# A change to a kernel

A Trainium2 kernel in raw Bass. Each change is traced through the code before it is run; then its result is given, and at the end why.

## The inputs

From the reference program:

~~~python
kernel_name = 'mk_audio_tower_d1_tok_audfeat512_r4_853c15'
~~~

The reference program's inputs, by name, type and shape:

~~~text
x: float32 [8, 64, 1000]
L0_tok_W1: float32 [202, 808]
L0_tok_b1: float32 [808]
L0_tok_W2: float32 [808, 128]
L0_tok_b2: float32 [128]
L0_attn_A: float32 [32, 32]
L0_attn_B: float32 [32, 128]
L0_attn_C: float32 [128, 32]
L0_attn_D: float32 [128]
L0_attn_log_dt: float32 [128]
L0_attn_W_out: float32 [128, 128]
L0_attn_b_out: float32 [128]
L0_ffn_Wuz: float32 [256, 128]
L0_ffn_buz: float32 [256]
L0_ffn_Wwz: float32 [256, 256]
L0_ffn_bwz: float32 [256]
L0_ffn_Wur: float32 [256, 128]
L0_ffn_bur: float32 [256]
L0_ffn_Wwr: float32 [256, 256]
L0_ffn_bwr: float32 [256]
L0_ffn_Wu: float32 [256, 128]
L0_ffn_bu: float32 [256]
L0_ffn_Ww: float32 [256, 256]
L0_ffn_bw: float32 [256]
L0_ffn_Wo: float32 [128, 256]
L0_ffn_bo: float32 [128]
~~~

## The kernel

This version passes the check below. Parts that the changes do not touch are left out, as marked.

~~~python
from contextlib import ExitStack
import concourse.bass as bass
from concourse import mybir
ALU = mybir.AluOpType
ACT = mybir.ActivationFunctionType
F32 = mybir.dt.float32
BF16 = mybir.dt.bfloat16
F16 = mybir.dt.float16
U32 = mybir.dt.uint32
AX = mybir.AxisListType.X
HALF_PI = 1.5707963267948966
TINY = 1e-30
TINY_POWER = 1e-34
# ... lines 14 to 21 left out
W_SCALE = 2.0 ** 8
H_SCALE = 2.0 ** 14
G_SCALE = W_SCALE * H_SCALE
W_CLAMP = 60000.0
OUT_AT, NORM_AT, TRANSPOSE_AT, LOGIT_AT, GATES_AT = 2, 4, 5, 6, 7
def audio_tower(nc, x, W1, b1, W2, b2, A, Bm, C, D, log_dt, W_out, b_out,
                Wuz, buz, Wwz, bwz, Wur, bur, Wwr, bwr, Wu, bu, Ww, bw, Wo, bo, dft, out):
    NB, NC, LEN = x.shape
    KP = dft.shape[0]
    PATCH = 2 * KP
    NS = LEN // PATCH
    NF = PATCH // 2 + 1
    T = NC * NS
    NT = T * NB
    HID = W1.shape[1]
    DM = W2.shape[1]
    N = A.shape[0]
    H = Wwz.shape[0]
    KH = H // 128
    CH = 16
    CT = CH * NB
    NCH = T // CH
    MC = -(-HID // 128)
    ML = HID - 128 * (MC - 1)
    NP = 4
    CP = NC // NP
    PT = CP * NS * NB
    HT = PT // 2
    QS = (-(-PT // CT) + 1) // 2, (PT // CT) // 2
    NG = 2 * NP
    GM = QS[0] * CT
    S0 = -(-NS // 2)
    assert CT == 128 and DM == 128 and KH == 2 and CP * NB == 128 and PT % CT == 0 and HT <= 512 and H == 256
    with ExitStack() as ctx:
        def sb(name, shape, dt=F32):
            return ctx.enter_context(nc.sbuf_tensor(name, shape, dt))
        def sem(name):
            return ctx.enter_context(nc.semaphore(name))
        x_sb = sb("x_sb", [128, NP, LEN])
        dft_sb = sb("dft_sb", [KP, 2, 2, NF])
        ident = sb("ident", [128, 128])
        ident_bf = sb("ident_bf", [128, 128], BF16)
        patT = sb("patT", [KP, 2, PT])
        magT = sb("magT", [NF, NT])
        angT = sb("angT", [NF, NT])
        absre = sb("absre", [NF, PT])
        imag = sb("imag", [NF, NP, PT])
        absim = sb("absim", [NF, NP, PT])
        neghalf = sb("neghalf", [NF, NP, PT])
        re2 = sb("re2", [NF, PT])
        im2 = sb("im2", [NF, PT])
        power = sb("power", [NF, PT])
        denom = sb("denom", [NF, PT])
        rdenom = sb("rdenom", [NF, PT])
        expo_ln = sb("expo_ln", [128, QS[0]])
# ... lines 77 to 82 stand in the diff
        vec_rows = sb("vec_rows", [1, 3, DM])
        ones_row = sb("ones_row", [1, 128])
        ones_sq = sb("ones_sq", [N, N])
        b2_bc = sb("b2_bc", [128, DM])
        bout_bc = sb("bout_bc", [128, DM])
        bo_bc = sb("bo_bc", [128, DM])
# ... lines 89 to 98 left out
        Wout_sb = sb("Wout_sb", [128, DM])
        WoutT = sb("WoutT", [128, DM])
        WDT = sb("WDT", [128, DM])
        C_sb = sb("C_sb", [DM, N])
        WCT = sb("WCT", [N, DM])
        Dcol = sb("Dcol", [DM, 1])
        A_sb = sb("A_sb", [N, N])
        AT = sb("AT", [N, N])
        B_sb = sb("B_sb", [N, DM])
        dtrow = sb("dtrow", [1, DM])
        dtsum = sb("dtsum", [1, 1])
        dtcol = sb("dtcol", [128, 1])
# ... lines 111 to 113 left out
        sqsum = sb("sqsum", [N, 1])
        scale0 = sb("scale0", [N, 1])
# ... lines 116 to 139 left out
        gin = sb("gin", [128, CH, 3, KH * NB])
        gparts = sb("gparts", [128, 3, CH, 3, KH * NB], BF16)
        gres = sb("gres", [128, CH // 2, KH * NB])
        SW = KH * NB
# ... lines 144 to 154 left out
        hchunk = sb("hchunk", [128, KH, CH, NB])
        logit = sb("logit", [128, DM])
        tanh_o = sb("tanh_o", [128, DM])
        sig_o = sb("sig_o", [128, DM])
        res = sb("res", [128, DM])
# ... lines 160 to 167 stand in the diff
        ps_s = [bank(0, N, CT // 2), bank(3, N, CT // 2)]
        ps_p = bank(2, 128, CT)
        ps_x = [bank(1, 128, CT), ps_p]
        ps_o = bank(7, 128, DM)
        x_in = [sem(f"x_in{g}") for g in range(NP)]
        dft_in = sem("dft_in")
        tok_in = sem("tok_in")
        rows_in = sem("rows_in")
        ssm_in = sem("ssm_in")
        gru_in = sem("gru_in")
        consts = sem("consts")
# ... lines 179 to 185 left out
        absre_done = sem("absre_done")
        rden_done = sem("rden_done")
        fold_done = sem("fold_done")
        re_read = sem("re_read")
        im_read = sem("im_read")
        re2_im2 = sem("re2_im2")
        absim_done = sem("absim_done")
        power_done = sem("power_done")
        mag_done = sem("mag_done")
        den_done = sem("den_done")
        tang_done = sem("tang_done")
        atan_done = sem("atan_done")
        sign_done = sem("sign_done")
        ang_done = sem("ang_done")
        su_act = sem("su_act")
        su_dve = sem("su_dve")
        su_pool = sem("su_pool")
        su_pe = sem("su_pe")
        sq_psum = sem("sq_psum")
# ... lines 205 to 259 left out
        logit_done = sem("logit_done")
        tanho_done = sem("tanho_done")
        sigo_done = sem("sigo_done")
        res_done = sem("res_done")
# ... lines 264 to 269 stand in the diff
        def group(n):
            return PT * (n // 2) + (n % 2) * GM, QS[n % 2]
        def msize(m):
            return 128 if m < MC - 1 else ML
        def gate_cols(m):
            return slice(m * NB, (m + 1) * NB)
        HALVES = 2 * NEWTON
        SLOTS, taken = {}, EARLY
        for n in range(NG):
            for m in range(MC):
# ... lines 280 to 284 left out
        for n in (NG - 2, NG - 1):
            for m in range(MC):
                for slot in range(2):
                    if (n, m) >= (NG - 2, SCAN_PIECE) and scanned < CH + SCAN_AHEAD:
                        SCANS[n, m, slot] = scanned
                        scanned += 1
        assert taken == HALVES and (NG - 2, SCAN_PIECE - 1, 0) not in SLOTS
        def newton_bank(i):
            at = [key[0] for key, j in SLOTS.items() if j == i]
            b = 2 if at and (at[0] % 2 or at[0] >= NG - 2) else 7
            return bank(b, N, N), bank(b, N, 2 * N)
        OUT_T = out.rearrange("b t d -> t b d")
        def scan(v, dst):
            return v.tensor_tensor_scan(out=dst, data0=coef[:].rearrange("p s i -> p (s i)"),
                                        data1=addend[:].rearrange("p s i -> p (s i)"), initial=0.0,
                                        op0=ALU.mult, op1=ALU.add)
        block = ctx.enter_context(nc.Block())
# ... lines 302 to 310 stand in the diff
                load(g)
            sp.dma_start(W1_sb[:], W1.rearrange("(k p) h -> p k h", p=NF)).then_inc(tok_in, 16)
            sp.dma_start(W2_sb[:, 0:MC - 1, :],
                         W2[0:128 * (MC - 1), :].rearrange("(m p) d -> p m d", p=128)).then_inc(tok_in, 16)
            sp.dma_start(W2_sb[0:ML, MC - 1, :], W2[128 * (MC - 1):HID, :]).then_inc(tok_in, 16)
            for g, (w, u) in enumerate(((Wwr, Wur), (Wwz, Wuz), (Ww, Wu))):
                sp.dma_start(wnat[:, g, :, :], w.rearrange("(m p) k -> p m k", p=128)).then_inc(gru_in, 16)
                sp.dma_start(wunat[:, g, :, :], u.rearrange("(m p) k -> p m k", p=128)).then_inc(gru_in, 16)
            sp.dma_start(wonat[:], Wo).then_inc(gru_in, 16)
            def store(c):
                sp.wait_ge(res_done, c + 1)
                sp.dma_start(OUT_T[bass.ds(c * CH, CH)], res[:]).then_inc(out_dma, 16)
            with sp.Fori(0, NCH) as c:
                store(c)
            sp.wait_ge(out_dma, 16 * NCH)
        @block.gpsimd
        def _(pool):
            pool.memset(ident[:], 0.0).then_inc(su_pool, 1)
            pool.memset(bias_rows[:], 0.0).then_inc(su_pool, 1)
# ... lines 330 to 343 stand in the diff
            for z in (XY[:].rearrange("p a n -> p (a n)"), Dn[:], negMT[:], AbarT[:], states[:]):
                pool.memset(z, 0.0).then_inc(consts, 1)
            pool.memset(coef[:].rearrange("p a n -> p (a n)"), 0.0).then_inc(consts, 1)
            pool.memset(addend[:].rearrange("p a n -> p (a n)"), 0.0).then_inc(consts, 1)
            pool.memset(hseq[:].rearrange("p a b n -> p (a b n)"), 0.0).then_inc(consts, 1)
            pool.memset(h_hi[:].rearrange("p a n -> p (a n)"), 0.0).then_inc(consts, 1)
            pool.memset(h_lo[:], 0.0).then_inc(consts, 1)
            pool.wait_ge(consts, 1)
# ... lines 352 to 365 stand in the diff
                pool.wait_ge(wT_done, g + 1)
                pool.tensor_scalar(part[0], src, W_CLAMP, -W_CLAMP, ALU.min, ALU.max).then_inc(wp_done, 1)
                pool.wait_ge(wp_done, 4 * g + 1)
                pool.tensor_tensor(wres[:], src, part[0], ALU.subtract).then_inc(wp_done, 1)
                pool.wait_ge(wp_done, 4 * g + 2)
                pool.tensor_copy(part[1], wres[:]).then_inc(wp_done, 1)
                pool.wait_ge(wp_done, 4 * g + 3)
                pool.tensor_tensor(part[2], wres[:], part[1], ALU.subtract).then_inc(wp_done, 1)
                pool.wait_ge(wp_done, 4 * g + 4)
            def tok_head(n):
                nq = group(n)[1]
                if n:
                    pool.wait_ge(y0_read, n)
                pool.wait_ge(out_read, n + 1)
                for q in range(nq):
                    last = pool.tensor_tensor(h1b[:, q, :], h1[:, q, :], bout_bc[:], ALU.add)
                last.then_inc(h1b_done, 1)
                pool.wait_ge(mv_done, n + 1)
                pool.tensor_scalar(var_eps[:, 0:nq], mv[:, 0:nq, 1], EPS, None, ALU.add).then_inc(ve_done, 1)
                pool.wait_ge(ve_done, n + 1)
                pool.tensor_tensor(rstd[:, 0:nq], var_eps[:, 0:nq], expo_ln[:, 0:nq], ALU.pow).then_inc(rstd_done, 1)
            tangent(0)
            fold(0)
            pool.wait_ge(su_act, 5)
            for n in range(1, NG):
                g = (n + 1) // 2
                if n % 2 and g < NP:
                    tangent(g)
                tok_head(n - 1)
# ... lines 395 to 403 stand in the diff
                src = gin[:, s0:s0 + CH // 2, g, :]
                part = [gparts[:, i, s0:s0 + CH // 2, g, :] for i in range(3)]
                pool.wait_ge(gin_done, 6 * c + 2 * g + 2)
                pool.sem_inc(pool_passed, 1)
                pool.tensor_copy(part[0], src).then_inc(gp_chain, 1)
                pool.wait_ge(gp_chain, base + 1)
                pool.tensor_tensor(gres[:], src, part[0], ALU.subtract).then_inc(gp_chain, 1)
                pool.wait_ge(gp_chain, base + 2)
                pool.sem_inc(pool_passed, 1)
                pool.tensor_copy(part[1], gres[:]).then_inc(gp_chain, 1)
                pool.wait_ge(gp_chain, base + 3)
                pool.tensor_tensor(part[2], gres[:], part[1], ALU.subtract).then_inc(gp_chain, 1)
            def post(c):
                pool.wait_ge(mv2_done, c + 1)
                pool.sem_inc(pool_passed, 1)
                pool.tensor_scalar(vare2[:], mv2[:, 1:2], EPS, None, ALU.add).then_inc(ve2_done, 1)
# ... lines 420 to 422 left out
            def copy_states(c, half):
                s0 = half * (CH // 2)
                pool.wait_ge(h_full, CH * c + s0 + CH // 2)
                pool.sem_inc(pool_passed, 1)
                pool.tensor_copy(hchunk[:, :, s0:s0 + CH // 2].rearrange("p k t b -> p t k b"),
                                 hseq[:, s0:s0 + CH // 2, :, 1].rearrange("p t (k b) -> p t k b", k=KH)
                                 ).then_inc(hchunk_done, 1)
            def result(c, first):
                pool.wait_ge(tanho_done, c + 1)
                pool.sem_inc(pool_passed, 1)
                pool.tensor_scalar(sig_o[:], tanh_o[:], 0.5, 0.5, ALU.mult, ALU.add).then_inc(sigo_done, 1)
# ... lines 434 to 437 left out
                pool.tensor_tensor(res[:], sig_o[:], hres[:, bass.ds(c * DM, DM)],
                                   ALU.add).then_inc(res_done, 1)
            def body(c, first, last, first_store=False):
# ... lines 441 to 445 left out
                if not last:
# ... lines 447 to 451 left out
                copy_states(c, 0)
                if not last:
                    pool.wait_ge(c_psum, CH * c + CH // 2)
# ... lines 455 to 460 stand in the diff
            body(1, False, False, True)
            with pool.Fori(2, NCH - 1) as c:
                body(c, False, False)
# ... lines 464 to 467 left out
        def _(act):
# ... lines 469 to 474 left out
            act.dma_start(Wout_sb[:], W_out).then_inc(ssm_in, 16)
            for i, v in enumerate((b2, b_out, bo)):
                act.dma_start(vec_rows[:, i, :], v.rearrange("(a d) -> a d", a=1)).then_inc(ssm_in, 16)
            act.wait_ge(ssm_in, 16 * 9)
            a.activation(dtrow[:], dtrow[:], ACT.Exp).then_inc(su_act, 1)
            def copy_patches(g, h):
                cols = patches(h)[2]
# ... lines 482 to 508 stand in the diff
                    act.wait_ge(nt_psum, i // 2 + 1)
                    a.activation(Dn[0:N, :], ps_nt, ACT.Copy).then_inc(dn_done, 1)
                else:
                    act.wait_ge(nx_psum, i // 2 + 1)
# ... lines 513 to 534 stand in the diff
                copy_patches(1, h)
            def ssm_tanh(c, k):
                act.wait_ge(s_psum, CH * c + k + 1)
                k1 = k % (CH // 2)
                a.activation(states[0:N, k * NB:(k + 1) * NB], ps_s[k // (CH // 2)][:, k1 * NB:(k1 + 1) * NB],
                             ACT.Tanh).then_inc(s_done, 1)
            def copy_weights(i):
                act.wait_ge(su_pe, 4 + i)
                if i < 3:
                    a.activation(wT[:, i, :], bank(WEIGHT_BANKS[i]), ACT.Copy,
                                 scale=W_SCALE * (0.5 if i == 2 else 1.0)).then_inc(wT_done, 1)
                elif i == 3:
                    a.activation(WuT[:, 0:4, :].rearrange("p a d -> p (a d)"), bank(WEIGHT_BANKS[3]), ACT.Copy,
                                 scale=G_SCALE).then_inc(wT_done, 1)
                else:
                    b = WEIGHT_BANKS[4]
                    a.activation(WuT[:, 4:6, :].rearrange("p a d -> p (a d)"), ps[:, b, 0:256], ACT.Copy,
                                 scale=G_SCALE)
                    a.activation(WoT[:].rearrange("p a d -> p (a d)"), ps[:, b, 256:512], ACT.Copy,
                                 scale=1.0 / H_SCALE).then_inc(wT_done, 1)
            def copy_xT(n):
                t0, nq = group(n)
                act.wait_ge(xT_psum, n + 1)
                a.activation(xlnT[:, t0:t0 + nq * CT], ps_row[:, 0:nq * CT], ACT.Copy).then_inc(xT_copied, 1)
# ... lines 559 to 564 left out
            for n in range(NG):
                nt = group(n)[1] * CT
                g = n // 2 + 1
                for m in range(MC):
                    p = MC * n + m
# ... lines 570 to 572 left out
                    a.activation(hid[0:k, p % 2, 0:nt], ps_hid[p % 2][0:k, 0:nt], ACT.Gelu,
                                 bias=biasT[0:k, m:m + 1]).then_inc(gelu_done, 1)
                    serial(n, m, 1)
                    if n and m == XT_PIECE:
                        copy_xT(n - 1)
# ... lines 578 to 588 stand in the diff
                        arctangent(g)
                    if n % 2 == 1 and g + 1 < NP and m in (4, 6):
                        copy_patches(g + 1, m // 2 - 2)
                    if (n, m) in WEIGHTS_AT:
                        copy_weights(WEIGHTS_AT[n, m])
                    if n == NG - 2 and m == SCAN_PIECE - 1:
                        act.wait_ge(c_w_psum, 1)
                        a.activation(WCT[:], bank(3)[0:N, 0:DM], ACT.Copy).then_inc(wct_done, 1)
            def copy_x2T(c):
                act.wait_ge(x2T_psum, c + 1)
                a.activation(x2T[:], ps_p, ACT.Copy).then_inc(x2T_done, 1)
            def copy_gin(c, i, first):
# ... lines 601 to 604 left out
                a.activation(gin[:, :, g, gate_cols(m)],
                             ps_x[i % 2].rearrange("p (t b) -> p t b", b=NB),
                             ACT.Identity, bias=gbias[:, i:i + 1]).then_inc(gin_done, 1)
            copy_x2T(0)
            copy_xT(NG - 1)
# ... lines 610 to 616 left out
            def body(c, out_before, post_next, scan_2, scan_3):
                for j in range(CH):
# ... lines 619 to 628 left out
                    a.activation(addend[:, :, 0], ps_gate[2], ACT.Tanh, scale=1.0 / G_SCALE).then_inc(c_done, 1)
# ... lines 630 to 633 left out
                    if out_before and j == LOGIT_AT + 1:
                        act.wait_ge(logit_done, c)
                        a.activation(tanh_o[:], logit[:], ACT.Tanh, scale=0.5).then_inc(tanho_done, 1)
# ... lines 637 to 643 left out
            a.activation(tanh_o[:], logit[:], ACT.Tanh, scale=0.5).then_inc(tanho_done, 1)
        @block.vector
        def _(dve):
            v = nc.vector
            dve.wait_ge(su_act, 1)
            v.tensor_scalar(dtrow[:], dtrow[:], 1e-4, 1.0, ALU.max, ALU.min).then_inc(su_dve, 1)
            dve.wait_ge(su_dve, 1)
            v.reduce_sum(dtsum[:], dtrow[:], AX).then_inc(su_dve, 1)
            v.transpose(AT[:], A_sb[:]).then_inc(su_dve, 1)
            def copy_patches(g, h):
                cols = patches(h)[2]
# ... lines 655 to 693 stand in the diff
            dve.wait_ge(bf_ident, 3)
            dve.wait_ge(consts, 14)
            for i, src in enumerate((AT, A_sb)):
                v.scalar_tensor_tensor(out=Mt[:, i, :], in0=src[:], scalar=negdt[0:N, :], in1=eye[0:N, :],
                                       op0=ALU.mult, op1=ALU.add).then_inc(su_dve, 1)
            dve.wait_ge(su_dve, 6)
            v.tensor_tensor(sq[:], Mt[:, 0, :], Mt[:, 0, :], ALU.mult).then_inc(su_dve, 1)
# ... lines 701 to 711 stand in the diff
            v.tensor_tensor(bsum[:], biasT[:, MC:MC + 3 * KH], biasT[:, MC + 3 * KH:MC + 6 * KH],
                            ALU.add).then_inc(su_dve, 1)
            dve.wait_ge(su_dve, 12)
            v.tensor_scalar(gbias[:], bsum[:], G_SCALE, None, ALU.mult).then_inc(su_dve, 1)
            v.tensor_scalar(WDT[:], WoutT[:], Dcol[:, 0:1], None, ALU.mult).then_inc(su_dve, 1)
            dve.wait_ge(tok_in, 48)
            v.tensor_scalar(W1_sb[:, 1, :], W1_sb[:, 1, :], 2.0, None, ALU.mult).then_inc(su_dve, 1)
# ... lines 719 to 721 left out
            def residual(n):
# ... lines 723 to 725 left out
                v.tensor_tensor(hres[:, t0:t0 + nq * DM], ps_row[:, 0:nq * DM],
                                h1b[:, 0:nq, :].rearrange("p q d -> p (q d)"), ALU.add).then_inc(y0_read, 1)
            def moments(n):
                nq = group(n)[1]
                dve.wait_ge(out_psum, n + 1)
                dve.wait_ge(su_act, 5)
                if n:
                    dve.wait_ge(h1b_done, n)
                for q in range(nq):
                    last = v.tensor_tensor(h1[:, q, :], ps_out[:, q * DM:(q + 1) * DM], b2_bc[:], ALU.add)
                last.then_inc(out_read, 1)
                dve.wait_ge(out_read, n + 1)
                for q in range(nq):
                    last = v.bn_stats(stats[:, q, :], h1[:, q, :])
                last.then_inc(st_done, 1)
                dve.wait_ge(st_done, n + 1)
                for q in range(nq):
                    last = v.bn_aggr(mv[:, q, :], stats[:, q, :])
                last.then_inc(mv_done, 1)
            def norm(n):
                dve.wait_ge(rstd_done, n + 1)
                for q in range(group(n)[1]):
                    last = v.tensor_scalar(xln[:, q, :], h1[:, q, :], mv[:, q, 0:1], rstd[:, q:q + 1],
                                           ALU.subtract, ALU.mult)
                last.then_inc(xln_done, 1)
            def discretize():
                dve.wait_ge(xy_done, NEWTON)
                v.scalar_tensor_tensor(out=AbarT[0:N, :], in0=XY[0:N, 1, :], scalar=2.0, in1=eye[0:N, :],
                                       op0=ALU.mult, op1=ALU.subtract).then_inc(bar_done, 1)
                dve.wait_ge(b_psum, 1)
                v.tensor_scalar(BbarT[:], bank(2)[:, 0:N], dtcol[:, 0:1], None, ALU.mult).then_inc(bar_done, 1)
            for n in range(NG):
                g = n // 2 + 1
                if n:
                    moments(n - 1)
                if n % 2 == 0 and g < NP:
                    read_spectra(g, 0)
                if n:
                    norm(n - 1)
# ... lines 765 to 772 stand in the diff
                        copy_patches(g + 1, 0)
                    angle(g)
                if n:
                    residual(n - 1)
                if n % 2 == 0 and g < NP:
# ... lines 778 to 785 stand in the diff
                    dve.wait_ge(h2_stored, c)
                v.tensor_tensor(h2[:], ps_p, hres[:, bass.ds(c * DM, DM)], ALU.add).then_inc(h2_done, 1)
            def post_stats(c):
                dve.wait_ge(h2_done, c + 1)
# ... lines 790 to 794 left out
            def post_norm(c):
                dve.wait_ge(rstd2_done, c + 1)
                v.tensor_scalar(x2[:], h2[:], mv2[:, 0:1], rstd2[:, 0:1], ALU.subtract,
                                ALU.mult).then_inc(x2_done, 1)
# ... lines 799 to 805 stand in the diff
                    t = CH * c + j
                    h_prev = hseq[:, (j - 1) % CH, :, 1]
                    dve.wait_ge(r_done, t + 1)
                    v.scalar_tensor_tensor(out=rh_hi[:], in0=tanh_r[:], scalar=1.0, in1=h_prev,
                                           op0=ALU.add, op1=ALU.mult).then_inc(rh_hi_done, 1)
                    v.scalar_tensor_tensor(out=rh[:], in0=tanh_r[:], scalar=1.0, in1=h_prev,
                                           op0=ALU.add, op1=ALU.mult).then_inc(rh_full, 1)
                    dve.wait_ge(rh_full, t + 1)
                    v.tensor_tensor(rh_lo[:], rh[:], rh_hi[:], ALU.subtract).then_inc(rh_lo_done, 1)
                    dve.wait_ge(z_done, t + 1)
                    v.tensor_scalar(zgate[:], tanh_z[:], 0.5, 0.5, ALU.mult, ALU.add).then_inc(zg_done, 1)
                    v.tensor_scalar(coef[:, :, 1], tanh_z[:], -0.5 * H_SCALE, 0.5 * H_SCALE, ALU.mult, ALU.add).then_inc(zh_done, 1)
                    dve.wait_ge(zg_done, t + 1)
                    v.tensor_tensor(addend[:, :, 1], zgate[:], h_prev, ALU.mult).then_inc(zh_done, 1)
# ... lines 820 to 828 left out
                    v.tensor_tensor(h_lo[:], hseq[:, j, :, 1], h_hi[:, :, 1],
                                    ALU.subtract).then_inc(h_lo_done, 1)
                    if not last and j == 0:
                        post_h2(c + 1, False)
                    if not last and j == 1:
                        post_stats(c + 1)
                    if not last and j == 2:
                        post_aggr(c + 1)
                    if not last and j == NORM_AT:
                        post_norm(c + 1)
                    if not first and j == LOGIT_AT:
                        dve.wait_ge(o_psum, c)
                        v.tensor_tensor(logit[:], ps_o, bo_bc[:], ALU.add).then_inc(logit_done, 1)
# ... lines 842 to 846 left out
            v.tensor_tensor(logit[:], ps_o, bo_bc[:], ALU.add).then_inc(logit_done, 1)
        @block.tensor
        def _(pe):
            mm, tr = nc.tensor.matmul, nc.tensor.transpose
# ... lines 851 to 876 stand in the diff
                                  start=k == 0, stop=k == 1)
                last.then_inc(spec_psum, 1)
            def wait_newton(i):
                pe.wait_ge(xy_done if i % 2 else dn_done, i // 2 + 1)
            def newton(i):
# ... lines 882 to 884 left out
                if i % 2 == 0:
                    mm(ps_nt, eye2[:], eye[:], start=True, stop=False)
                    mm(ps_nt, negMT[:], XY[:, 0, :], start=False, stop=True).then_inc(nt_psum, 1)
                else:
                    mm(ps_nx[:, 0:N], XY[:, 1, :], Dn[:], start=True, stop=True)
                    mm(ps_nx[:, N:2 * N], Dn[:], XY[:, 1, :], start=True, stop=True).then_inc(nx_psum, 1)
# ... lines 891 to 914 stand in the diff
            def ssm_step(c, k, first=False):
                if not first:
                    pe.wait_ge(s_done, CH * c + k)
                k0, k1 = (k - 1) % CH, k % (CH // 2)
                mm(ps_s[k // (CH // 2)][:, k1 * NB:(k1 + 1) * NB], AbarT[:], states[:, k0 * NB:(k0 + 1) * NB],
                   start=False, stop=(k1 == CH // 2 - 1), skip_group_check=True).then_inc(s_psum, 1)
            def ssm_out(c, first):
# ... lines 922 to 924 left out
                mm(ps_p, states[0:N, :], WCT[:], start=True, stop=True).then_inc(p_psum, 1)
            def transpose_weights(i):
                b = WEIGHT_BANKS[i]
                if i == 0:
                    pe.wait_ge(gru_in, 16 * 7)
                    pe.wait_ge(re_read, 2 * NP)
                    pe.wait_ge(im_read, 2 * NP)
                if i >= 3:
                    pe.wait_ge(wT_done, i - 2)
                if i < 3:
                    for k in range(KH):
                        for m in range(KH):
                            last = tr(bank(b)[:, k * H + m * 128:k * H + (m + 1) * 128],
                                      wnat[:, i, m, k * 128:(k + 1) * 128], ident[:])
                elif i == 3:
                    for u in range(4):
                        last = tr(bank(b)[:, u * 128:(u + 1) * 128], wunat[:, u // 2, u % 2, :], ident[:])
                else:
                    for u in range(4, 6):
                        tr(bank(b)[:, (u - 4) * 128:(u - 3) * 128], wunat[:, u // 2, u % 2, :], ident[:])
                    for k in range(KH):
                        last = tr(bank(b)[:, 256 + k * 128:384 + k * 128], wonat[:, k * 128:(k + 1) * 128],
# ... lines 947 to 967 left out
            def up(n, m, half):
# ... lines 969 to 971 left out
                feats = (magT, angT)[half]
                last = mm(ps_hid[p % 2][0:k, 0:nq * CT], W1_sb[:, half, m * 128:m * 128 + k],
                          feats[:, t0:t0 + nq * CT], start=half == 0, stop=half == 1)
                if half == 1:
                    last.then_inc(hid_psum, 1)
            def down(n, m):
                nq = group(n)[1]
                p = MC * n + m
# ... lines 980 to 983 left out
                for q in range(nq):
                    last = mm(ps_out[:, q * DM:(q + 1) * DM], hid[0:k, p % 2, q * 128:(q + 1) * 128],
                              W2_sb[0:k, m, :], start=(m == 0 and q == 0), stop=(m == MC - 1),
                              skip_group_check=True)
                if m == MC - 1:
                    last.then_inc(out_psum, 1)
            def transpose_x(n):
                pe.wait_ge(xln_done, n + 1)
                for q in range(group(n)[1]):
                    last = tr(ps_row[:, q * 128:(q + 1) * 128], xln[:, q, :], ident[:])
                last.then_inc(xT_psum, 1)
            def skip(n):
                t0, nq = group(n)
                pe.wait_ge(xT_copied, n + 1)
                for q in range(nq):
# ... lines 999 to 1005 stand in the diff
                shared = n % 2 == 0 and n < NG - 2 and n > 0
                if n % 2 == 0:
                    pe.wait_ge(ang_done, n // 2 + 1)
                for m in range(MC):
# ... lines 1010 to 1017 left out
                    if n % 2 == 0 and g < NP and m in (0, 2):
                        if m == 0 and n:
                            wait_newton(SLOTS[n, 0, 0] - 1)
                        spectra(g, m // 2)
# ... lines 1022 to 1066 left out
            def recur_lo(g, state):
                for m in range(KH):
                    for k in range(KH):
                        last = mm(ps_gate[g][:, gate_cols(m)], w_first[:, g, k, m * 128:(m + 1) * 128],
# ... lines 1071 to 1073 left out
            def output_product(c, k):
                if k == 0:
                    pe.wait_ge(hchunk_done, 2 * c + 2)
                last = mm(ps_o, hchunk[:, k].rearrange("p t b -> p (t b)"), WoT[:, k, :],
# ... lines 1078 to 1180 left out
~~~

## The check

Each version is built for the chip and then run in the instruction-level simulator with its race detector on. The run must end, and the outputs must be finite and agree with the reference within bounds. A version can fail by a data race, a semaphore race, a deadlock, NaN or inf, wrong values, a read of memory that it has not written, or a refusal by the build. The simulator fills memory that was never written with NaN and refuses most reads of bytes that still belong to an earlier tile.

## Change 1, to the kernel above

~~~diff
--- before.py
+++ after.py
@@ -77,6 +77,7 @@
         W1_sb = sb("W1_sb", [NF, 2, HID])
         W2_sb = sb("W2_sb", [128, MC, DM])
         bias_rows = sb("bias_rows", [32, 128])
+        spare = sb("spare", [1, 3])
         biasT = sb("biasT", [128, 32])
         bsum = sb("bsum", [128, 3 * KH])
         gbias = sb("gbias", [128, 3 * KH])
@@ -160,8 +161,12 @@
         ps = ctx.enter_context(nc.psum_tensor("ps", [128, 8, 512], F32))
         def bank(i, p=128, w=512):
             return ps[0:p, i, 0:w]
-        ps_patT = [bank(k, KP) for k in range(2)]
-        ps_re, ps_im = bank(2, NF, HT), bank(3, NF, HT)
+        def ps_patT(k, g, h):
+            return bank(k + (4 if (g, h) == (0, 1) else 0), KP)
+        def ps_re(g, h):
+            return bank(6 if (g, h) == (0, 1) else 2, NF, HT)
+        def ps_im(g, h):
+            return bank(7 if (g, h) == (0, 1) else 3, NF, HT)
         ps_hid = [bank(4), bank(5)]
         ps_out, ps_row = bank(6), bank(7)
         ps_gate = [bank(4 + g, 128, SW) for g in range(3)]
@@ -264,6 +269,8 @@
         out_dma = sem("out_dma")
         def tile(t, g):
             return t[:, PT * g:PT * (g + 1)]
+        def half(t, h):
+            return t[:, h * HT:(h + 1) * HT]
         def patches(h):
             s0, s1 = (0, S0) if h == 0 else (S0, NS)
             return s0, s1, slice(128 * s0, 128 * s1)
@@ -302,9 +309,7 @@
         @block.sync
         def _(sp):
             def load(g):
-                for b in range(NB):
-                    sp.dma_start(x_sb[b * CP:(b + 1) * CP, g, :],
-                                 x[b, CP * g:CP * (g + 1), :]).then_inc(x_in[g], 16)
+                sp.dma_start(x_sb[:, g, :], x[:, CP * g:CP * (g + 1), :]).then_inc(x_in[g], 16)
             load(0)
             sp.dma_start(dft_sb[:], dft).then_inc(dft_in, 16)
             for g in range(1, NP):
@@ -330,14 +335,6 @@
             pool.wait_ge(su_pool, 2)
             pool.affine_select(out=ident[:], in_=ident[:], compare_op=ALU.not_equal, fill=1.0, base=0,
                                pattern=[[-1, 128]], channel_multiplier=1).then_inc(consts, 1)
-            pool.dma_start(bias_rows[0:MC - 1, :],
-                           b1[0:128 * (MC - 1)].rearrange("(m p) -> m p", p=128)).then_inc(rows_in, 16)
-            pool.dma_start(bias_rows[MC - 1:MC, 0:ML],
-                           b1[128 * (MC - 1):HID].rearrange("(m p) -> m p", m=1)).then_inc(rows_in, 16)
-            for i, v in enumerate((bur, buz, bu, bwr, bwz, bw)):
-                r = MC + KH * i
-                pool.dma_start(bias_rows[r:r + KH, :],
-                               v.rearrange("(m p) -> m p", p=128)).then_inc(rows_in, 16)
             pool.memset(ones_row[:], 1.0).then_inc(consts, 1)
             pool.memset(ones_sq[:], 1.0).then_inc(consts, 1)
             pool.memset(expo_ln[:], -0.5).then_inc(consts, 1)
@@ -352,14 +349,25 @@
             pool.tensor_copy(ident_bf[:], ident[:]).then_inc(bf_ident, 1)
             pool.tensor_copy(eye[:], ident[:, 0:N]).then_inc(bf_ident, 1)
             pool.tensor_scalar(eye2[:], ident[:, 0:N], 2.0, None, ALU.mult).then_inc(bf_ident, 1)
+            pool.dma_start(bias_rows[0:MC - 1, :],
+                           b1[0:128 * (MC - 1)].rearrange("(m p) -> m p", p=128)).then_inc(rows_in, 16)
+            pool.dma_start(bias_rows[MC - 1:MC, 0:ML],
+                           b1[128 * (MC - 1):HID].rearrange("(m p) -> m p", m=1)).then_inc(rows_in, 16)
+            for i, v in enumerate((bur, buz, bu, bwr, bwz, bw)):
+                r = MC + KH * i
+                pool.dma_start(bias_rows[r:r + KH, :],
+                               v.rearrange("(m p) -> m p", p=128)).then_inc(rows_in, 16)
             def tangent(g):
-                pool.wait_ge(rden_done, g + 1)
-                pool.wait_ge(absim_done, g + 1)
-                pool.tensor_tensor(absim[:, g, :], absim[:, g, :], rdenom[:], ALU.mult).then_inc(tang_done, 1)
+                for h in range(2):
+                    v = half(absim[:, g, :], h)
+                    pool.wait_ge(rden_done, 2 * g + h + 1)
+                    pool.wait_ge(absim_done, 2 * g + h + 1)
+                    pool.tensor_tensor(v, v, half(rdenom, h), ALU.mult).then_inc(tang_done, 1)
             def fold(g):
-                pool.wait_ge(atan_done, g + 1)
-                pool.tensor_tensor(neghalf[:, g, :], absim[:, g, :], neghalf[:, g, :],
-                                   ALU.subtract).then_inc(fold_done, 1)
+                for h in range(2):
+                    pool.wait_ge(atan_done, 2 * g + h + 1)
+                    pool.tensor_tensor(half(neghalf[:, g, :], h), half(absim[:, g, :], h),
+                                       half(neghalf[:, g, :], h), ALU.subtract).then_inc(fold_done, 1)
             def split_weights(g):
                 src = wT[:, g, :]
                 part = [w.rearrange("p k h -> p (k h)") for w in (w_first[:, g], w_rest[:, 0, g], w_rest[:, 1, g])]
@@ -395,9 +403,10 @@
                 if n % 2 and g < NP:
                     fold(g)
                 if n == NG - 2:
-                    for g in range(3):
-                        split_weights(g)
-            tok_head(NG - 1)
+                    split_weights(0)
+                    split_weights(1)
+                if n == NG - 1:
+                    split_weights(2)
             def split(c, half, g):
                 s0 = half * (CH // 2)
                 base = 24 * c + 12 * half + 4 * g
@@ -455,6 +464,7 @@
                     for g in range(3):
                         split(c + 1, 0, g)
             post(0)
+            tok_head(NG - 1)
             for g in range(3):
                 split(0, 0, g)
             body(0, True, False)
@@ -482,27 +492,32 @@
                 act.wait_ge(patT_psum, 2 * g + h + 1)
                 if g and h == 0:
                     act.wait_ge(spec_psum, 2 * g)
-                a.activation(patT[:, 0, cols], ps_patT[0][:, 0:cols.stop - cols.start],
+                a.activation(patT[:, 0, cols], ps_patT(0, g, h)[:, 0:cols.stop - cols.start],
                              ACT.Copy).then_inc(patT0_copied, 1)
             def abs_re(g, h):
                 act.wait_ge(spec_psum, 2 * g + h + 1)
                 if g and h == 0:
                     act.wait_ge(ang_done, g)
-                a.activation(absre[:, h * HT:(h + 1) * HT], ps_re, ACT.Abs).then_inc(absre_done, 1)
-            def square_re(g):
-                act.wait_ge(absre_done, 2 * g + 2)
-                a.activation(re2[:], absre[:], ACT.Square).then_inc(re2_im2, 1)
-            def square_im(g):
-                act.wait_ge(im_read, 2 * g + 2)
-                a.activation(im2[:], imag[:, g, :], ACT.Square).then_inc(re2_im2, 1)
-            def abs_im(g):
-                a.activation(absim[:, g, :], imag[:, g, :], ACT.Abs).then_inc(absim_done, 1)
+                a.activation(absre[:, h * HT:(h + 1) * HT], ps_re(g, h), ACT.Abs).then_inc(absre_done, 1)
+            def square_re(g, h):
+                act.wait_ge(absre_done, 2 * g + h + 1)
+                a.activation(half(re2, h), half(absre, h), ACT.Square).then_inc(re2_im2, 1)
+            def square_im(g, h):
+                act.wait_ge(im_read, 2 * g + h + 1)
+                a.activation(half(im2, h), half(imag[:, g, :], h), ACT.Square).then_inc(re2_im2, 1)
+            def abs_im(g, h):
+                a.activation(half(absim[:, g, :], h), half(imag[:, g, :], h), ACT.Abs).then_inc(absim_done, 1)
             def magnitude(g):
-                act.wait_ge(power_done, g + 1)
-                a.activation(tile(magT, g), power[:], ACT.Sqrt).then_inc(mag_done, 1)
+                for h in range(2):
+                    act.wait_ge(power_done, 2 * g + h + 1)
+                    a.activation(half(tile(magT, g), h), half(power, h), ACT.Sqrt).then_inc(mag_done, 1)
             def arctangent(g):
-                act.wait_ge(tang_done, g + 1)
-                a.activation(absim[:, g, :], absim[:, g, :], ACT.Arctan).then_inc(atan_done, 1)
+                for h in range(2):
+                    v = half(absim[:, g, :], h)
+                    act.wait_ge(tang_done, 2 * g + h + 1)
+                    a.activation(v, v, ACT.Arctan).then_inc(atan_done, 1)
+            def load_table(i, f):
+                a.activation(spare[:, i:i + 1], ones_row[:, 0:1], f)
             def newton(i):
                 ps_nt, ps_nx = newton_bank(i)
                 if i % 2 == 0:
@@ -513,22 +528,27 @@
                     a.activation(XY[0:N].rearrange("p a n -> p (a n)"), ps_nx, ACT.Copy).then_inc(xy_done, 1)
             for h in range(2):
                 copy_patches(0, h)
+            act.wait_ge(su_pe, 1)
+            a.activation(dtcol[:], bank(3)[:, 0:1], ACT.Copy, scale=1.0 / DM).then_inc(su_act, 1)
+            act.wait_ge(consts, 14)
+            load_table(0, ACT.Sqrt)
             for h in range(2):
                 abs_re(0, h)
-            square_re(0)
-            square_im(0)
-            abs_im(0)
+                square_re(0, h)
+                square_im(0, h)
+                abs_im(0, h)
+            magnitude(0)
+            load_table(1, ACT.Arctan)
             act.wait_ge(su_pe, 3)
-            a.activation(dtcol[:], ps_row[:, 0:1], ACT.Copy, scale=1.0 / DM).then_inc(su_act, 1)
-            magnitude(0)
-            a.activation(WoutT[:], ps_hid[1][:, 0:128], ACT.Copy).then_inc(su_act, 1)
-            a.activation(biasT[:], ps_hid[0][:, 0:32], ACT.Copy).then_inc(su_act, 1)
-            a.activation(b2_bc[:], ps_out[:, 0:DM], ACT.Copy)
-            a.activation(bout_bc[:], ps_out[:, DM:2 * DM], ACT.Copy).then_inc(su_act, 1)
-            a.activation(bo_bc[:], ps_out[:, 2 * DM:3 * DM], ACT.Copy).then_inc(su_act, 1)
+            a.activation(WoutT[:], bank(1)[:, 0:128], ACT.Copy).then_inc(su_act, 1)
+            a.activation(biasT[:], bank(0)[:, 0:32], ACT.Copy).then_inc(su_act, 1)
+            a.activation(b2_bc[:], bank(2)[:, 0:DM], ACT.Copy)
+            a.activation(bout_bc[:], bank(2)[:, DM:2 * DM], ACT.Copy).then_inc(su_act, 1)
+            a.activation(bo_bc[:], bank(2)[:, 2 * DM:3 * DM], ACT.Copy).then_inc(su_act, 1)
             for i in range(EARLY // 2):
                 newton(i)
             arctangent(0)
+            load_table(2, ACT.Gelu)
             for i in range(EARLY // 2, EARLY):
                 newton(i)
             for h in range(2):
@@ -578,11 +598,15 @@
                     if n % 2 == 0 and g < NP:
                         if m == 1:
                             abs_re(g, 0)
+                        if m == 2:
+                            square_re(g, 0)
+                            square_im(g, 0)
+                            abs_im(g, 0)
                         if m == 3:
                             abs_re(g, 1)
-                            square_re(g)
-                            square_im(g)
-                            abs_im(g)
+                            square_re(g, 1)
+                            square_im(g, 1)
+                            abs_im(g, 1)
                         if m == 4:
                             magnitude(g)
                     if n % 2 == 1 and g < NP and m == 2:
@@ -655,39 +679,42 @@
                 dve.wait_ge(patT_psum, 2 * g + h + 1)
                 if g and h == 0:
                     dve.wait_ge(spec_psum, 2 * g)
-                v.tensor_scalar(patT[:, 1, cols], ps_patT[1][:, 0:cols.stop - cols.start], 0.0, None,
+                v.tensor_scalar(patT[:, 1, cols], ps_patT(1, g, h)[:, 0:cols.stop - cols.start], 0.0, None,
                                 ALU.add).then_inc(patT1_copied, 1)
             def read_spectra(g, h):
                 cols = slice(h * HT, (h + 1) * HT)
                 dve.wait_ge(spec_psum, 2 * g + h + 1)
-                v.tensor_scalar(imag[:, g, cols], ps_im, 0.0, None, ALU.add).then_inc(im_read, 1)
+                v.tensor_scalar(imag[:, g, cols], ps_im(g, h), 0.0, None, ALU.add).then_inc(im_read, 1)
                 dve.wait_ge(absre_done, 2 * g + h + 1)
-                v.tensor_scalar(neghalf[:, g, cols], ps_re, 0.0, HALF_PI, ALU.is_lt, ALU.mult).then_inc(re_read, 1)
-            def add_power(g):
-                dve.wait_ge(re2_im2, 2 * g + 2)
-                v.scalar_tensor_tensor(out=power[:], in0=re2[:], scalar=TINY_POWER, in1=im2[:],
-                                       op0=ALU.max, op1=ALU.add).then_inc(power_done, 1)
+                v.tensor_scalar(neghalf[:, g, cols], ps_re(g, h), 0.0, HALF_PI, ALU.is_lt, ALU.mult).then_inc(re_read, 1)
+            def add_power(g, h):
+                dve.wait_ge(re2_im2, 4 * g + 2 * h + 2)
+                v.scalar_tensor_tensor(out=half(power, h), in0=half(re2, h), scalar=TINY_POWER,
+                                       in1=half(im2, h), op0=ALU.max, op1=ALU.add).then_inc(power_done, 1)
             def denominator(g):
-                dve.wait_ge(mag_done, g + 1)
-                v.scalar_tensor_tensor(out=denom[:], in0=absre[:], scalar=TINY, in1=tile(magT, g),
-                                       op0=ALU.max, op1=ALU.add).then_inc(den_done, 1)
-                dve.wait_ge(den_done, g + 1)
-                v.reciprocal(rdenom[:], denom[:]).then_inc(rden_done, 1)
+                for h in range(2):
+                    dve.wait_ge(mag_done, 2 * g + h + 1)
+                    v.scalar_tensor_tensor(out=half(denom, h), in0=half(absre, h), scalar=TINY,
+                                           in1=half(tile(magT, g), h), op0=ALU.max,
+                                           op1=ALU.add).then_inc(den_done, 1)
+                for h in range(2):
+                    dve.wait_ge(den_done, 2 * g + h + 1)
+                    v.reciprocal(half(rdenom, h), half(denom, h)).then_inc(rden_done, 1)
             def sign(g):
-                dve.wait_ge(absim_done, g + 1)
+                dve.wait_ge(absim_done, 2 * g + 2)
                 v.tensor_scalar(imag[:, g, :].bitcast(U32), imag[:, g, :].bitcast(U32), 0x80000000, None,
                                 ALU.bitwise_and).then_inc(sign_done, 1)
             def angle(g):
                 dve.wait_ge(sign_done, g + 1)
-                dve.wait_ge(fold_done, g + 1)
-                v.scalar_tensor_tensor(out=tile(angT, g).bitcast(U32), in0=neghalf[:, g, :].bitcast(U32),
-                                       scalar=0x7fffffff, in1=imag[:, g, :].bitcast(U32),
-                                       op0=ALU.bitwise_and, op1=ALU.bitwise_or).then_inc(ang_done, 1)
+                for h in range(2):
+                    dve.wait_ge(fold_done, 2 * g + h + 1)
+                    last = v.scalar_tensor_tensor(
+                        out=half(tile(angT, g), h).bitcast(U32), in0=half(neghalf[:, g, :], h).bitcast(U32),
+                        scalar=0x7fffffff, in1=half(imag[:, g, :], h).bitcast(U32),
+                        op0=ALU.bitwise_and, op1=ALU.bitwise_or)
+                last.then_inc(ang_done, 1)
             for h in range(2):
                 copy_patches(0, h)
-            for h in range(2):
-                read_spectra(0, h)
-            add_power(0)
             dve.wait_ge(su_act, 2)
             v.tensor_scalar(negdt[:], dtcol[:], -0.5, None, ALU.mult).then_inc(su_dve, 1)
             dve.wait_ge(su_dve, 4)
@@ -701,11 +728,15 @@
             v.tensor_scalar(negMT[0:N, :], Mt[:, 0, :], -1.0, None, ALU.mult).then_inc(su_dve, 1)
             dve.wait_ge(su_dve, 8)
             v.reduce_sum(sqsum[:], sq[:], AX).then_inc(su_dve, 1)
+            read_spectra(0, 0)
+            add_power(0, 0)
             dve.wait_ge(sq_psum, 1)
-            v.reciprocal(scale0[:], ps_row[0:N, 256:257]).then_inc(su_dve, 1)
+            v.reciprocal(scale0[:], bank(5)[0:N, 0:1]).then_inc(su_dve, 1)
             dve.wait_ge(su_dve, 10)
             v.tensor_scalar(XY[0:N].rearrange("p a n -> p (a n)"), Mt[:].rearrange("p a n -> p (a n)"),
                             scale0[:, 0:1], None, ALU.mult).then_inc(su_dve, 1)
+            read_spectra(0, 1)
+            add_power(0, 1)
             denominator(0)
             sign(0)
             dve.wait_ge(su_act, 4)
@@ -765,8 +796,9 @@
                 if n == NG - 2:
                     discretize()
                 if n % 2 == 0 and g < NP:
+                    add_power(g, 0)
                     read_spectra(g, 1)
-                    add_power(g)
+                    add_power(g, 1)
                 if n % 2 == 1 and g < NP:
                     sign(g)
                     if g + 1 < NP:
@@ -778,8 +810,6 @@
                     denominator(g)
                 if n % 2 == 1 and g + 1 < NP:
                     copy_patches(g + 1, 1)
-            moments(NG - 1)
-            norm(NG - 1)
             def post_h2(c, first):
                 dve.wait_ge(p_psum, c + 1)
                 if not first:
@@ -799,7 +829,9 @@
             post_h2(0, True)
             post_stats(0)
             post_aggr(0)
+            moments(NG - 1)
             post_norm(0)
+            norm(NG - 1)
             residual(NG - 1)
             def body(c, first, last):
                 for j in range(CH):
@@ -851,26 +883,27 @@
             def transposes(g, h):
                 s0, s1, cols = patches(h)
                 if h == 0:
-                    pe.wait_ge(x_in[g], 16 * NB)
-                if 2 * g + h:
+                    pe.wait_ge(x_in[g], 16)
+                if 2 * g + h > 1:
                     pe.wait_ge(patT0_copied, 2 * g + h)
                     pe.wait_ge(patT1_copied, 2 * g + h)
                 for k in range(2):
                     for sg in range(s0, s1):
                         n0 = sg * PATCH + k * KP
-                        last = tr(ps_patT[k][:, (sg - s0) * 128:(sg - s0 + 1) * 128],
+                        last = tr(ps_patT(k, g, h)[:, (sg - s0) * 128:(sg - s0 + 1) * 128],
                                   x_sb[:, g, n0:n0 + KP], ident[:])
                 last.then_inc(patT_psum, 1)
             def spectra(g, h):
                 if h == 0:
                     if g == 0:
                         pe.wait_ge(dft_in, 16)
+                        pe.wait_ge(su_act, 2)
                     pe.wait_ge(patT0_copied, 2 * g + 2)
                     pe.wait_ge(patT1_copied, 2 * g + 2)
-                if 2 * g + h:
+                if 2 * g + h > 1:
                     pe.wait_ge(re_read, 2 * g + h)
                     pe.wait_ge(im_read, 2 * g + h)
-                for part, dst in ((0, ps_re), (1, ps_im)):
+                for part, dst in ((0, ps_re(g, h)), (1, ps_im(g, h))):
                     for k in range(2):
                         v = patT[:, k, :].rearrange("p (s b c) -> p c s b", s=NS, b=NB)
                         last = mm(dst, dft_sb[:, k, part, :], v[:, h * (CP // 2):(h + 1) * (CP // 2)],
@@ -891,24 +924,26 @@
             pe.wait_ge(consts, 1)
             for h in range(2):
                 transposes(0, h)
-            for h in range(2):
-                spectra(0, h)
+            pe.wait_ge(su_dve, 2)
             pe.wait_ge(consts, 14)
-            pe.wait_ge(su_dve, 2)
-            mm(ps_row[:, 0:1], ones_row[:], dtsum[:], start=True, stop=True).then_inc(su_pe, 1)
-            mm(ps_out[:, 0:3 * DM], ones_row[:], vec_rows[:].rearrange("p a d -> p (a d)"),
+            mm(bank(3)[:, 0:1], ones_row[:], dtsum[:], start=True, stop=True).then_inc(su_pe, 1)
+            spectra(0, 0)
+            pe.wait_ge(su_dve, 9)
+            mm(bank(5)[0:N, 0:1], ones_sq[:], sqsum[:], start=True, stop=True).then_inc(sq_psum, 1)
+            spectra(0, 1)
+            pe.wait_ge(re_read, 1)
+            mm(bank(2)[:, 0:3 * DM], ones_row[:], vec_rows[:].rearrange("p a d -> p (a d)"),
                start=True, stop=True).then_inc(su_pe, 1)
             pe.wait_ge(rows_in, 16 * 8)
-            tr(ps_hid[0][:, 0:32], bias_rows[:], ident[0:32, 0:32])
-            tr(ps_hid[1][:, 0:128], Wout_sb[:], ident[:]).then_inc(su_pe, 1)
-            pe.wait_ge(su_dve, 9)
-            pe.wait_ge(su_act, 2)
-            mm(ps_row[0:N, 256:257], ones_sq[:], sqsum[:], start=True, stop=True).then_inc(sq_psum, 1)
-            transposes(1, 0)
+            tr(bank(0)[:, 0:32], bias_rows[:], ident[0:32, 0:32])
+            tr(bank(1)[:, 0:128], Wout_sb[:], ident[:]).then_inc(su_pe, 1)
             pe.wait_ge(su_dve, 11)
+            pe.wait_ge(im_read, 2)
             for i in range(EARLY):
                 newton(i)
-            transposes(1, 1)
+            pe.wait_ge(su_act, 6)
+            for h in range(2):
+                transposes(1, h)
             def ssm_input(c, half):
                 mm(ps_s[half], BbarT[:], xlnT[:, bass.ds(c * CT + half * (CT // 2), CT // 2)], start=True,
                    stop=False, skip_group_check=True)
@@ -999,7 +1034,6 @@
                     last = mm(ps_row[:, q * DM:(q + 1) * DM], xlnT[:, t0 + q * CT:t0 + (q + 1) * CT], WDT[:],
                               start=(q == 0), stop=(q == nq - 1), skip_group_check=True)
                 last.then_inc(y0_psum, 1)
-            pe.wait_ge(su_act, 6)
             pe.wait_ge(su_dve, 15)
             for n in range(NG):
                 g = n // 2 + 1
~~~

### Trace

1. Hunks in order.
- `spare` [1,3] is added.
- `ps_patT`, `ps_re`, `ps_im` become functions: (g,h)=(0,1) uses banks 4/5, 6, 7; all others use 0/1, 2, 3.
- `half` helper.
- One x DMA per group.
- Pool: bias DMAs move later; `tangent`/`fold` per half; `split_weights(2)` at n=NG-1; `tok_head(NG-1)` moves after `post(0)`.
- Act: per-half spectra ops; `load_table`; dtcol from bank 3; WoutT bank 1, biasT bank 0, broadcasts bank 2.
- DVE: per-half ops; scale0 from bank 5; `moments/norm(NG-1)` move into the post(0) sequence.
- PE: waits become `2*g+h > 1`; setup matmuls go to banks 3, 5, 2, 0, 1; `su_act, 6` moves before `transposes(1,h)`.

2. x load. The destination is `x_sb[:, g, :]`, [128, LEN]; the source is [NB, CP, LEN] with CP*NB=128. The flat order b*CP+c matches the old partition placement. The wait `x_in[g], 16` matches one DMA. Whether the builder accepts the unequal ranks is not printed.

3. Banks 4 and 5. `transposes(0,1)` writes banks 4/5, a fresh region, so no copy wait is needed. DVE reads bank 5 in `copy_patches(0,1)`. PE next writes bank 5 for the sq product, after `spectra(0,0)`, which waits `patT1_copied, 2`. Closed by that wait. DVE reads `bank(5)[0:N,0:1]` after `sq_psum, 1`; later PE writes to ps_hid follow `su_dve, 11`, and the reciprocal is increment 10.

4. Bank 3. The dtsum matmul gives su_pe=1; Act copies dtcol, su_act=2 (Exp was 1). `spectra(0,0)` writes ps_im to bank 3 behind `pe.wait_ge(su_act, 2)`. Can this deadlock? dtcol follows Act's `copy_patches(0,h)`, which need only patT_psum; the matmul needs su_dve 2 and consts 14. No cycle.

5. `load_table` reads `ones_row`, ordered by `consts, 14`, and writes a distinct `spare` element each time. Nothing reads `spare`.

6. Counts. re2_im2 gains 2 per half: (0,0) reaches 2, (0,1) 4, (3,1) 16 = 4*3+2+2. power, mag, den, rden, tang, atan, fold and absim gain 1 per half, matching `2g+h+1`. `sign` waits absim 2g+2, covering both square_im and abs_im readers of imag, which precede it on Act. `abs_im(g,h)` follows `square_im`, whose `im_read` wait stands earlier on the same queue.

7. DVE setup order. su_dve: 1-3 start, 4 negdt, 5-6 Mt, 7 sq, 8 negMT, 9 sqsum. `read_spectra(0,0)` needs spec_psum 1, which needs only su_act 2 and the copies. PE then waits su_dve 9 for sq; DVE gave 9 before `read_spectra`. `add_power(0,0)` needs Act's squares, which need im_read 1, given. No cycle.

8. Bank 2. ps_re(0,0) is read by Act `abs_re` and by DVE; DVE waits `absre_done` first, so `re_read, 1` covers both before the vec_rows matmul overwrites it. DVE's read of bank 3 (imag) runs beside Act on bank 2: different banks. Act reads bank 2 after `su_pe, 3`. Banks 0/1 were last read by copies with count 1, covered by `patT*_copied, 2`. vec_rows and Wout_sb are loaded under `ssm_in`, reached through su_act 1, su_dve 2.

9. Newton in the early phase. For i<EARLY, `at` is empty so b=7, now ps_im(0,1). DVE reads it in `read_spectra(0,1)`; `pe.wait_ge(im_read, 2)` closes that. Bank 6, ps_re(0,1), is read under re_read 2; its next writer is `down` into ps_out, after `ang_done, 1`, which follows that read on DVE through the fold chain. Can Act block? Act runs `magnitude(0)`, then `su_pe, 3`, then newton; PE gives su_pe 3 after re_read 1 and rows_in. No cycle.

10. `transposes(1,h)` writes banks 0/1 after `su_act, 6`; WoutT is 3 and biasT 4, so both reads are finished. `spectra(1,0)` writes banks 2/3, also after su_act 6 (bo_bc), with re_read 2.

11. bias DMAs on Pool: the `bias_rows` memset is ordered by `su_pool, 2`, which still precedes them. Eight DMAs give 128 = 16*8.

12. Per-half reuse across groups. In the main loop `square_re(g,0)` at m=2 writes re2 half 0; the previous reader is `add_power(g-1,0)`, before ang_done g, which `abs_re(g,0)` waits for. `add_power(g,h)` rewrites power after `magnitude(g-1)`; DVE waited mag_done in `denominator(g-1)`. rdenom is rewritten after `angle(g-1)`, which waited fold, which follows tangent on Pool via atan. Within a group, `add_power(g,0)` comes before `read_spectra(g,1)`, after `norm(n-1)`. It needs Act at m=2, which needs im_read 2g+1, given earlier. PE `spectra(g,1)` at m=2 needs re_read 2g+1, also given. At n=6 g=4, so `discretize` does not meet these. Act at m=3 waits im_read 2g+2, which needs `add_power(g,0)` first, satisfied by m=2. No cycle appears.

13. Tail reorder. Pool: `post(0)` waits mv2_done 1, then `tok_head(7)` waits y0_read 7, out_read 8, mv_done 8. DVE: post_h2(0), stats, aggr (mv2_done 1), `moments(7)` needs out_psum 8, h1b_done 7; `post_norm(0)` needs rstd2 from `post(0)`; `norm(7)` needs rstd_done 8 from tok_head(7). That order is consistent. post_h2(0) waits p_psum 1: does PE produce it without xln_done 8? Act's passing order is `copy_x2T(0)` before `copy_xT(NG - 1)`. The question is whether PE issues `transpose_x(7)` before the x2T transpose or `ssm_out(0)`. DVE now gives x2_done 1 before xln_done 8 and needs only p_psum 1 and out_psum 8 from PE. If PE put `transpose_x(7)` ahead of `ssm_out(0)`, there would be a cycle. Those lines are left out. The SCANS table places CH+SCAN_AHEAD scan steps inside n=6,7, which points to the chunk-0 output arriving near the loop's end.

14. Hazards in the tail. `tok_head(7)` writes h1b after y0_read 7; `residual(7)` reads h1b after `norm(7)`, which waited rstd_done 8, raised after h1b on Pool; its own wait lines are left out. `post(0)` uses vare2/rstd2, separate from var_eps/rstd. post_h2(0) reads hres chunk 0, written by `residual(0)` long before. The `pool_passed` increments keep their number and order, since tok_head adds none.

15. `split_weights(2)` at the end of n=7 waits wT_done 3 and wp_done 9-12, after splits 0 and 1 at n=6: the same sequence. It now follows `tok_head(6)`, which removes a possible block. The Pool loop variable `g` is no longer overwritten, and it is recomputed every trip. The name `half` is shadowed by parameters in `split`, `copy_states`, `up`, `ssm_input`, none of which calls the helper in printed lines.

16. Weighing. No printed line shows a race or a cycle. The riskiest new access is the newton write into bank 7 over ps_im(0,1), closed by `pe.wait_ge(im_read, 2)`; next is bank 3, closed by `su_act, 2`. The open points are the unseen PE tail order and the DMA rank. The forecast is a pass.

Verdict before the run: it passes the check (chance of passing: 66 in 100).

### Result

The version passed the check.

## Why change 1 passed

A near version read memory that it had not written, or went out of bounds:

~~~text
RuntimeError: Attempt to read data for sbuf tensor spare (id: 26) accessed memory that's uninitialized
~~~

From that version to this one:

~~~diff
--- before.py
+++ after.py
@@ -78,5 +78,5 @@
         W2_sb = sb("W2_sb", [128, MC, DM])
         bias_rows = sb("bias_rows", [32, 128])
-        spare = sb("spare", [1, 2])
+        spare = sb("spare", [1, 3])
         biasT = sb("biasT", [128, 32])
         bsum = sb("bsum", [128, 3 * KH])
@@ -517,6 +517,6 @@
                     act.wait_ge(tang_done, 2 * g + h + 1)
                     a.activation(v, v, ACT.Arctan).then_inc(atan_done, 1)
-            def load_table(f):
-                a.activation(spare[:, 1:2], spare[:, 0:1], f)
+            def load_table(i, f):
+                a.activation(spare[:, i:i + 1], ones_row[:, 0:1], f)
             def newton(i):
                 ps_nt, ps_nx = newton_bank(i)
@@ -531,5 +531,6 @@
             act.wait_ge(su_pe, 1)
             a.activation(dtcol[:], bank(3)[:, 0:1], ACT.Copy, scale=1.0 / DM).then_inc(su_act, 1)
-            load_table(ACT.Sqrt)
+            act.wait_ge(consts, 14)
+            load_table(0, ACT.Sqrt)
             for h in range(2):
                 abs_re(0, h)
@@ -538,5 +539,5 @@
                 abs_im(0, h)
             magnitude(0)
-            load_table(ACT.Arctan)
+            load_table(1, ACT.Arctan)
             act.wait_ge(su_pe, 3)
             a.activation(WoutT[:], bank(1)[:, 0:128], ACT.Copy).then_inc(su_act, 1)
@@ -548,5 +549,5 @@
                 newton(i)
             arctangent(0)
-            load_table(ACT.Gelu)
+            load_table(2, ACT.Gelu)
             for i in range(EARLY // 2, EARLY):
                 newton(i)
~~~

The weakest new access is the table-warming activation on ScalarE. Its result is never used, but its input is still read, and the check fails a read of memory that the kernel has not written. This version reads `ones_row[:, 0:1]`, which Pool writes in `pool.memset(ones_row[:], 1.0).then_inc(consts, 1)`. The line `act.wait_ge(consts, 14)` stands before `load_table(0, ACT.Sqrt)` and holds for the two later calls on the same queue; 14 is the value that PE already waited for in the passing kernel before reading `ones_row`. The outputs `spare[:, i:i + 1]` for i = 0, 1, 2 fit the shape [1, 3], each written once and read by no printed line.

The near version ran `a.activation(spare[:, 1:2], spare[:, 0:1], f)`. `spare` is new in this change and the diffs show its one use: no line writes element 0, and all three calls read it. The first of them on the ScalarE queue, `load_table(ACT.Sqrt)`, makes the read that the message reports for the tensor `spare`. The rule comes from the check and the message. On a chip that value would go unused, so harm is unlikely (not run).

The reused PSUM banks hold through `pe.wait_ge(su_act, 2)` for bank 3, `pe.wait_ge(re_read, 1)` for bank 2 and `pe.wait_ge(im_read, 2)` for bank 7. The pass is the simulator's and settles nothing about the chip.

The trace in hindsight. Step 5 decided it: `load_table` reads `ones_row` behind `consts, 14`. Steps 4, 8 and 9 closed banks 3, 2 and 7. Step 16 ranked bank 7 riskiest; the near version failed on `spare`. Step 7 overstates one point: `spec_psum` 1 also needs `pe.wait_ge(dft_in, 16)`, a DMA wait that adds no cycle. Rested on left-out lines: step 8 (nine `ssm_in` DMAs, five not printed), step 9 (`SLOTS` filling, so b=7), step 13 (PE's tail order, guessed from SCANS), step 14 (waits of `residual`). The result settles two doubts for the simulator: the builder accepts the single x DMA of unequal ranks, and the reordered tail has no cycle.

To carry over. When a change adds a dummy activation whose output is discarded, such as one that preloads a table, check that its input bytes have a writer and that something orders that write before the first call, such as a wait on that writer's semaphore.
